# A change to a kernel

A Trainium2 kernel in raw Bass. Each change is traced through the code before it is run; then its result is given, and at the end why.

## The inputs

The reference program's inputs, by name, type and shape:

~~~text
x: float32 [8, 512, 256]
cond_256: float32 [8, 64]
L0_cond_q_right: float32 [4, 64]
L0_cond_spectral_gate: float32 [1, 1, 1, 64]
L0_ffn_W_in: float32 [256, 256]
L0_ffn_b_in: float32 [256]
L0_ffn_W_gate: float32 [256, 8]
L0_ffn_b_gate: float32 [8]
L0_ffn_W1: float32 [8, 256, 1024]
L0_ffn_b1: float32 [8, 1024]
L0_ffn_W2: float32 [8, 1024, 256]
L0_ffn_b2: float32 [8, 256]
L0_ffn_W_out: float32 [256, 256]
L0_ffn_b_out: float32 [256]
~~~

## The kernel

This version passes the check below. Parts that the changes do not touch are left out, as marked.

~~~python
import concourse.bass as bass
from concourse import mybir
from contextlib import ExitStack
def moe_program(nc, x, cond, q_right, gate, W_in, b_in, W_gate, b_gate, W1, b1, W2, b2, W_out, b_out, out):
    f32, f16, bf16, i32 = mybir.dt.float32, mybir.dt.float16, mybir.dt.bfloat16, mybir.dt.int32
    ALU, ACT, AX = mybir.AluOpType, mybir.ActivationFunctionType, mybir.AxisListType
    P = 128
    N, D = x.shape
    E, _, F = W1.shape
    KD, KF = D // P, F // P
    NT = N // P
    K = 2
    TS = 256
    H = TS // P
    NBIG = -((E * (TS - 1) - K * N) // TS)
    NUNIT = (K * N + E * (P - 1)) // P - NBIG * H
    NSTEP = NBIG + NUNIT
    NTILE = NBIG + (NUNIT + H - 1) // H
    NA = NBIG * H + NUNIT
    BROWS = NBIG * TS
    CH = D // 4
    NCOND = cond.shape[0]
    XG = 4
    NG = NT // XG
    NP = NT // 2
    LG = 2
# ... lines 27 to 32 stand in the diff
        def sb(name, shape, dt):
            return ctx.enter_context(nc.sbuf_tensor(name, shape, dt))
        def sem(name):
            return ctx.enter_context(nc.semaphore(name))
        bank = [ctx.enter_context(nc.psum_tensor(f"bank{i}", [P, 512], f32)) for i in range(8)]
        FB = [bank[i] for i in (0, 1, 6, 7)]
        XB = [bank[i] for i in (2, 3)]
# ... lines 40 to 43 left out
        ZB = [bank[i] for i in (0, 1, 4, 6, 5)]
        NZ = len(ZB)
        w1s = sb("w1s", [P, E, 2, KD, F], f16)
        w2s = sb("w2s", [P, E, 2, KF, D], f16)
        ident = sb("ident", [P, P], f32)
        ident16 = sb("ident16", [P, P], f16)
        ones = sb("ones", [P, P], f32)
        ones16 = sb("ones16", [P, P], f16)
        ones3 = sb("ones3", [3, P], bf16)
        before = sb("before", [P, P], f16)
        mask = sb("mask", [P, CH], f32)
        iota_row = sb("iota_row", [P, P], f32)
        iota_e = sb("iota_e", [P, E], f32)
        first_row = sb("first_row", [1, NSTEP], f32)
        t16 = sb("t16", [P, NT], f16)
        iota16 = sb("iota16", [P, P, 2], f16)
        widx = sb("widx", [P, K, 2], f32)
        dhalf = sb("dhalf", [P, 2 * K, NA], f32)
        dsum = sb("dsum", [P, NA], f32)
        pad_row = sb("pad_row", [P, NA], f32)
        scan_keep = sb("scan_keep", [P, E, NT], f32)
        qsrc = sb("qsrc", [P, 4 + NCOND + 1], f32)
        wgr = sb("wgr", [P, KD, E], f32)
        brow = sb("brow", [E * KF + KD, P], f32)
        bgr = sb("bgr", [1, E], f32)
        b2b = sb("b2b", [P, E, D], f32)
        boutb = sb("boutb", [P, D], f32)
        wout = sb("wout", [P, KD, D], f32)
# ... lines 72 to 79 left out
        bT = sb("bT", [P, E * KF + KD], f32)
        bg = sb("bg", [P, E], f32)
        front1 = w1s[:, 1:E].bitcast(f32).rearrange("p e l k f -> p (e l k f)")
        front2 = w2s[:, 1:E].bitcast(f32).rearrange("p e l k f -> p (e l k f)")
        def cut1(at, n, pattern, **sizes):
            return front1[:, at:at + n].rearrange(pattern, **sizes)
        def cut2(at, n, pattern, **sizes):
# ... lines 87 to 93 stand in the diff
        b3f = front1[0:3, 12544:12544 + 3 * D].rearrange("p (q d) -> p q d", q=3)
        b3r = front1[0:3, 13312:13312 + 3 * D // 2].bitcast(bf16).rearrange("p (q d) -> p q d", q=3)
        bin3 = front1[0:3, 13696:13696 + D].bitcast(bf16)
        xt_sb = cut2(0, NT * D, "p (i t k c) -> p i t k c", t=2, k=KD, c=P)
        xt_t = cut2(0, NT * D, "p (t k c) -> p t k c", k=KD, c=P)
        lgt = cut2(12256, LG * 4 * P, "p (g c) -> p g c", g=LG)
        TE = NT * E
        lg, dl, ex, pr, t3 = (cut2(8192 + i * TE, TE, "p (t e) -> p t e", t=NT) for i in range(5))
        oh = cut2(9472, K * TE, "p (k t e) -> p k t e", k=K, t=NT)
        ohs = cut2(9984, K * TE, "p (k t e) -> p k t e", k=K, t=NT)
        incl, sv = (cut2(10496 + i * TE, TE, "p (e t) -> p e t", e=E) for i in range(2))
        ohc = front2[:, 11008:11008 + NA * NT // 2].bitcast(f16).rearrange("p (b c q) -> p b c q", c=NA, q=2)
        m16 = sb("m16", [P, E, NT], f16)
        mx = sb("mx", [P, 6, NT], f32)
        route = sb("route", [P, K, NT], f32)
        cnt = sb("cnt", [P, 8, E], f32)
        small = sb("small", [P, 6, E], f32)
        cnti = sb("cnti", [P, 4, E], i32)
        order_i = sb("order_i", [P, E], i32)
        pre = sb("pre", [P, E, E], f32)
        pick = sb("pick", [P, E, E], f32)
        etmp = sb("etmp", [P, E, E], f32)
        slot = sb("slot", [P, K, NT], f32)
        sloti = sb("sloti", [P, 3, K, NT], i32)
        slot16 = sb("slot16", [P, 2, K, NT], f16)
        ptmp = sb("ptmp", [P, NA], f32)
        dmap = sb("dmap", [P, NA], f32)
        dst = sb("dst", [P, NA], i32)
        src = sb("src", [P, 2, NA], i32)
        tile_e = sb("tile_e", [1, NSTEP], i32)
        te = front2[0:1, 8192:8192 + 2 * NSTEP * E].rearrange("p (s a e) -> p s a e", s=2, a=NSTEP)
# ... lines 125 to 140 left out
        hf = sb("hf", [P, 1 + E], f32)
        hbr = sb("hbr", [P, 3, E], f32)
        h12 = sb("h12", [P, E, 2], f32)
        kk = sb("kk", [P, 6, E], f32)
        cbits = sb("cbits", [P, 3, 2, E], i32)
        b1p = sb("b1p", [P, E, KF], f32)
        b1sq = sb("b1sq", [P, E, KF], f32)
        zj = sb("zj", [P, 2 * D], bf16)
        RAW = KD * F
# ... lines 150 to 162 stand in the diff
        bpc = region[0:3, RR:RR + 2 * D].rearrange("p (s d) -> p s d", s=2)
        raw2 = region[:, RR + RAW:RR + 2 * RAW].rearrange("p (k d) -> p k d", k=KF)
        w1u = region[:, RR:RR + 2 * RAW].bitcast(f16).rearrange("p (s l k f) -> p s l k f", s=2, l=2, k=KD)
        ohb = region[:, 0:K * P * NT // 2].bitcast(f16).rearrange("p (k b c q) -> p k b c q", k=K, c=P, q=2)
        oha = region[:, 4096:4096 + K * NA * NT // 2].bitcast(f16).rearrange("p (k b c q) -> p k b c q", k=K, c=NA, q=2)
        CT = 2
        NS = NT // CT
        SF = CT * K * D
# ... lines 171 to 173 left out
        def pairs(i):
            at = fin1[:, i * SF:(i + 1) * SF] if i < NF1 else fin2[:, (i - NF1) * SF:(i - NF1 + 1) * SF]
            return at.rearrange("p (t k d) -> p t k d", t=CT, k=K)
# ... lines 177 to 179 left out
        XC = NT // 4
        xres = [region[:, (KF + 2 * KD) * TS:MU],
                w1s[:, 0].bitcast(f32).rearrange("p l k f -> p (l k f)"),
                w2s[:, 0].bitcast(f32).rearrange("p l k f -> p (l k f)"),
                region[:, RR + RAW:RR + 2 * RAW]]
        def residual(i):
            c, q = divmod(i, XC // CT)
            return xres[c][:, q * CT * D:(q + 1) * CT * D].rearrange("p (t d) -> p t d", t=CT)
# ... lines 188 to 191 left out
        s_w1, s_w2 = sem("w1_loaded"), sem("w2_loaded")
# ... lines 193 to 231 left out
        s_wsq = sem("weff_squared")
        s_sx = sem("z_scale_ready")
        s_zlo = sem("z_split")
        s_ho = sem("exponents_ready")
# ... lines 236 to 241 stand in the diff
        s_r0h, s_r0l = sem("first_rows_high"), sem("first_rows_low")
        s_mp = sem("mid_product")
        s_mf = sem("mid_relu")
        s_mh, s_mq = sem("mid_high"), sem("mid_split")
# ... lines 246 to 259 left out
        TH = NT // 2
        x_h, out_h, z_h = (a.rearrange("(h p t) d -> h p t d", h=2, p=P) for a in (x, out, zbuf))
        y_h = ybuf[0:K * N, :].rearrange("(h p t k) d -> h p t k d", h=2, p=P, k=K)
        def tokens(a, t, n):
            return a[t // TH][:, t % TH:t % TH + n]
        def quarter(j, i):
            if i < 2:
                return raw1[:, i, :], w1s[:, j, 0, i, :], w1s[:, j, 1, i, :], s12[:, j, 0:1].bitcast(f32)
            k = slice((i - 2) * KF // 2, (i - 1) * KF // 2)
            return tuple(a.rearrange("p k d -> p (k d)") for a in (raw2[:, k], w2s[:, j, 0, k], w2s[:, j, 1, k])
                         ) + (s12[:, j, 1:2].bitcast(f32),)
        def later(i, n):
            return not isinstance(i, int) or i >= n
        GT = (NBIG - 1) // E
# ... lines 274 to 277 left out
        def first_step(a):
            return a if a < NBIG else NBIG + (a - NBIG) * H
        def halves(a):
            return H if a < NTILE - 1 else NA - (NTILE - 1) * H
        def last_step(a):
            return first_step(a) + (0 if a < NBIG else halves(a) - 1)
        def place(v):
# ... lines 285 to 290 stand in the diff
            return mids[:, v % 2, l, b, :] if v < NBIG else midu[:, v % 2, l, b, :]
        def tiles(eng, step):
            for a in range(GT + 1):
                step(a, a % 2, 0, a - 1, (a + 2) // 2)
# ... lines 295 to 298 left out
            for a in range((E - 1) * GT + 1, NBIG):
# ... lines 300 to 303 left out
        def load_channels(eng, half):
            rows = slice(half * CH, (half + 1) * CH)
            with nc.allow_non_contiguous_dma(reason="a few hundred words, one per channel"):
                eng.dma_start(qsrc[rows, 4:4 + NCOND], cond.rearrange("c q -> q c")).then_inc(s_q, 16)
                eng.dma_start(qsrc[rows, 0:4], q_right.rearrange("c q -> q c")).then_inc(s_q, 16)
        def load_gate(eng, half):
            rows = slice(half * CH, (half + 1) * CH)
            with nc.allow_non_contiguous_dma(reason="one word per channel"):
                eng.dma_start(qsrc[rows, 4 + NCOND:5 + NCOND], gate.rearrange("c q -> q c")).then_inc(s_gt, 16)
        @block.sync
        def _(sp):
            load_channels(sp, 0)
            sp.dma_start(winr[:], W_in.rearrange("(k p) n -> p k n", p=P)).then_inc(s_win, 16)
            for g in range(NG):
                sp.dma_start(xin[:, g * XG:(g + 1) * XG], tokens(x_h, g * XG, XG)).then_inc(s_x[g], 16)
            sp.dma_start(wout[:], W_out.rearrange("(k p) n -> p k n", p=P)).then_inc(s_late, 16)
            sp.dma_start(boutb[:], b_out.partition_broadcast(P)).then_inc(s_late, 16)
            def load_w1(j):
# ... lines 322 to 328 stand in the diff
                    sp.wait_ge(s_wl, 4 * j)
# ... lines 330 to 335 stand in the diff
                if q == 2:
                    sp.wait_ge(s_yp, NBIG + H)
                if q == NS // 2 - 2:
                    sp.wait_ge(s_mp, 4 * (NSTEP - 1))
                for i in range(2 * q, 2 * q + 2):
# ... lines 341 to 347 stand in the diff
            sp.wait_ge(s_ord, 1)
            load_w1(0)
            load_w2(0)
            for i in range(2, NP):
                store_z(i)
            sp.wait_ge(s_f[H - 1], 16)
# ... lines 354 to 359 stand in the diff
                if a < NBIG and phase(a) == 2 and j < E:
                    load_w2(j)
                if NBIG + 1 <= a < NBIG + NS // 2 - 1:
                    load_residual(a - NBIG - 1)
            for q in range(NS // 2 - 2, NS // 2):
                load_residual(q)
            for p in range(2):
                sp.wait_ge(s_sc[p], sum(16 * halves(a) for a in range(p, NTILE, 2)))
            for i in range(2):
                sp.dma_start(pairs(i)[:, 0:1], tokens(y_h, i * CT, 1)).then_inc(s_y0[i], 16)
            for i in range(2, NS):
                sp.dma_start(pairs(i), tokens(y_h, i * CT, CT)).then_inc(s_yi[i], 16)
            sp.wait_ge(s_o, NS - 1)
            sp.dma_start(tokens(out_h, (NS - 2) * CT, CT), residual(NS - 2)).then_inc(s_st2, 16)
            for t in range(CT):
                sp.wait_ge(s_o, NS + t)
                sp.dma_start(tokens(out_h, (NS - 1) * CT + t, 1), residual(NS - 1)[:, t:t + 1]
                             ).then_inc(s_st2, 16)
            sp.wait_ge(s_st2, 16 * 3)
            sp.wait_ge(s_st, 16 * (NS - 2))
        @block.gpsimd
        def _(pool):
# ... lines 382 to 399 left out
            g.tensor_copy(ident16[:], ident[:])
# ... lines 401 to 406 left out
            g.iota(first_row[:, 0:NBIG], [[TS, NBIG]], base=0, channel_multiplier=0,
                   allow_small_or_imprecise_dtypes=True)
            g.iota(first_row[:, NBIG:NSTEP], [[P, NUNIT]], base=0, channel_multiplier=0,
                   allow_small_or_imprecise_dtypes=True)
            g.iota(t16[:], [[0, 2], [1, NT // 2]], base=1, channel_multiplier=NT // 2, allow_small_or_imprecise_dtypes=True)
            g.iota(iota16[:], [[1, P], [0, 2]], base=0, channel_multiplier=0, allow_small_or_imprecise_dtypes=True)
            g.iota(widx[:], [[1, K], [K * N // 2, 2]], base=0, channel_multiplier=0,
                   allow_small_or_imprecise_dtypes=True)
            g.iota(pad_row[:], [[P, NA]], base=K * N + 2, channel_multiplier=1,
                   allow_small_or_imprecise_dtypes=True)
            link(g.memset(scan_keep[:], 1.0))
            g.memset(scan_keep[:, :, 0:1], 0.0).then_inc(s_const, 1)
# ... lines 419 to 427 left out
            g.tensor_copy(bin3[:, 0:D], bpc[:, 0, :])
            g.tensor_copy(bin3[:, D:2 * D], bpc[:, 0, :]).then_inc(s_b3, 1)
            def table(j):
# ... lines 431 to 444 left out
                g.tensor_tensor(b1p[:, j, :], bT[:, 0:E * KF].rearrange("p (e c) -> p e c", e=E)[
                    :, bass.ds(e, 1), :].rearrange("p e c -> p (e c)"),
                    cbits[:, 2, 1, j:j + 1].bitcast(f32).to_broadcast([P, KF]), ALU.mult).then_inc(s_tab, 1)
            def gather(a):
                for h in range(halves(a)):
                    at = src[:, 1, a * H + h:a * H + h + 1]
                    g.indirect_dma_start(out=gx[:, a % 2, h, :], out_offset=None, in_=zbuf,
                                         in_offset=bass.IndirectOffsetOnAxis(ap=at, axis=0)
                                         ).then_inc(s_g[a % 2] if a else s_f[h], 16)
            def scatter(a):
                for h in range(halves(a)):
                    pool.wait_ge(s_ys, first_step(a) + 1 + (h if a >= NBIG else 0))
                    at = dst[:, a * H + h:a * H + h + 1]
                    g.indirect_dma_start(out=ybuf, out_offset=bass.IndirectOffsetOnAxis(ap=at, axis=0),
# ... lines 459 to 463 left out
            pool.wait_ge(s_ho, 1)
            table(0)
            for a in range(NTILE):
                if a + 2 < NTILE:
# ... lines 468 to 474 stand in the diff
                if a:
                    scatter(a - 1)
            scatter(NTILE - 1)
            for i in range(NS - 2):
                pool.wait_ge(s_o, i + 1)
                pool.dma_start(tokens(out_h, i * CT, CT), residual(i)).then_inc(s_st, 16)
        @block.scalar
        def _(act):
            s = nc.scalar
            load_channels(act, 1)
            act.dma_start(brow[0:E * KF, :], b1.rearrange("e (c p) -> (e c) p", p=P)).then_inc(s_brow, 16)
            act.dma_start(brow[E * KF:E * KF + KD, :], b_in.rearrange("(k p) -> k p", p=P)).then_inc(s_brow, 16)
# ... lines 487 to 494 left out
            def copy_xt(i):
                act.wait_ge(s_xtp, i + 1)
                s.activation(xt_sb[:, i].rearrange("p t k c -> p (t k c)"), TB[i % 2][:], ACT.Copy
                             ).then_inc(s_xt, 1)
            def exp(g):
                act.wait_ge(s_ml, g + 1)
                t = slice(g * LT, (g + 1) * LT)
# ... lines 502 to 508 stand in the diff
                s.activation(w1s[:, j, 0].rearrange("p k f -> p (k f)"), raw1.rearrange("p k f -> p (k f)"),
                             ACT.Square, accum_out=wss[:, 0:1]).then_inc(s_sq1, 1)
            def w2_squares(j):
                act.wait_ge(s_w2, 32 * (j + 1))
                s.activation(w2s[:, j, 0].rearrange("p k f -> p (k f)"), raw2.rearrange("p k f -> p (k f)"),
                             ACT.Square, accum_out=wss[:, 1:2]).then_inc(s_sq2, 1)
            def piece(j, i):
                act.wait_ge(s_s, j + 1)
                raw, high, _, scale = quarter(j, i)
                s.activation(high, raw, ACT.Copy, scale=scale).then_inc(s_wh, 1)
            def copy_logits(g):
                act.wait_ge(s_lgp, g + 1)
                s.activation(lgt[:, g], LB[g][:], ACT.Copy).then_inc(s_lgc, 1)
# ... lines 522 to 524 left out
            for i in range(NP // 2, NP):
# ... lines 526 to 528 left out
                if i == 9:
                    act.wait_ge(s_we, 1)
                    s.activation(zj[:], weff.rearrange("p k d -> p (k d)"), ACT.Square,
# ... lines 532 to 542 left out
            for i in range(4):
                piece(0, i)
            act.wait_ge(s_te, 1)
            act.wait_ge(s_ho, 1)
            act.wait_ge(s_r0p, 1)
# ... lines 548 to 554 stand in the diff
                s.activation(xsr[:, a % 2, :, rows],
                             XB[v % 2][:].bitcast(f16)[:, 0:2 * KD * n].rearrange("p (m t) -> p m t", m=2 * KD),
                             ACT.Copy).then_inc(s_xc, 1)
            def step(v):
                r = act.value_load(tile_e[0:1, v:v + 1], min_val=0, max_val=E - 1)
                n, j = cols(v), rank_of(v)
                if v < NBIG and (v == 0 or phase(v) == 0 and rank_of(v) > 0):
                    act.wait_ge(s_tab, j + 1)
                for b in range(4):
                    act.wait_ge(s_mp, v * 4 + (b + 1))
                    if v:
                        act.wait_ge(s_mq, v * 4 + (b - 3))
                    for c in range(2):
                        f = 2 * b + c
                        m = s.activation(midf[:, b, c * n:(c + 1) * n], FB[b][:, c * n:(c + 1) * n], ACT.Relu,
# ... lines 570 to 576 stand in the diff
                        w1_squares(j + 1)
                        w2_squares(j + 1)
                    if 0 < phase(v) < 3:
                        for i in range(2):
                            piece(j + 1, 2 * (phase(v) - 1) + i)
            for v in range(NSTEP):
                step(v)
            def copy_mix(i, par):
# ... lines 585 to 587 left out
                s.activation(zt[:, par].rearrange("p t k c -> p (t k c)"), bank[par][:], ACT.Copy).then_inc(s_zt, 1)
            def scale_first(i, par):
# ... lines 590 to 594 left out
                for t in range(CT):
                    if i < 2:
                        act.wait_ge(s_y0[i] if t == 0 else s_yi[i], 16)
                    s.activation(y1r[:, par, t, :], pairs(i)[:, t, 0, :], ACT.Copy,
                                 scale=route[:, 0, i * CT + t:i * CT + t + 1]).then_inc(s_y1, 1)
                if i >= 1:
                    copy_mix(i - 1, 1 - par)
            for p in range(2):
                act.wait_ge(s_sc[p], sum(16 * halves(a) for a in range(p, NTILE, 2)))
            for i in range(2):
                act.dma_start(pairs(i)[:, 1:2], tokens(y_h, i * CT + 1, 1)).then_inc(s_yi[i], 16)
# ... lines 606 to 608 left out
        def _(dve):
# ... lines 610 to 619 left out
            for at, n in ((1, 3), (7, 1), (9, 1), (14, 1)):
                v.memset(flat[:, at:at + n], -1.0)
            for rows, at, n in ((slice(0, CH), 17, 3), (slice(0, CH), 23, 1), (slice(CH, P), 18, 1),
                                (slice(CH, P), 21, 1)):
                last = v.memset(flat[rows, at:at + n], -1.0)
            link(last)
            dve.wait_ge(s_q, 16 * 4)
            def row(first, rows, r):
                t = qsrc[rows, first:first + 4].rearrange("p (c d) -> p c d", d=2)
                return t[:, ::(-1 if r & 2 else 1), ::(-1 if r & 1 else 1)]
            for half in range(2):
                rows = slice(half * CH, (half + 1) * CH)
                for k in range(2):
                    v.tensor_copy(lq[rows, k, :].rearrange("p (c d) -> p c d", d=2), row(4, rows, 2 * k + half))
# ... lines 634 to 655 left out
            v.tensor_copy(bT[:], bank[7][:, 0:E * KF + KD]).then_inc(s_bt, 1)
            dve.wait_ge(s_bt, 1)
            v.tensor_copy(binrep[:], bc(bT[:, E * KF:E * KF + KD].unsqueeze(2), [P, KD, P])).then_inc(s_rep, 1)
# ... lines 659 to 673 left out
            link(v.tensor_tensor(b1sq[:].rearrange("p e c -> p (e c)"), bT[:, 0:E * KF], bT[:, 0:E * KF], ALU.mult))
            link(v.tensor_tensor(binsq[:], bT[:, E * KF:E * KF + KD], bT[:, E * KF:E * KF + KD], ALU.mult))
# ... lines 676 to 683 left out
            def powers(j, at):
                dve.wait_ge(s_sp, j + 1)
                link(v.tensor_copy(wn[:, j], at))
# ... lines 687 to 697 left out
            def z_scale():
                dve.wait_ge(s_xm3, 1)
                v.tensor_copy(sqo[:, 1:1 + E], bank[5][:, 256:256 + E])
                link(v.tensor_scalar(zbd[:, 0:1], bank[5][:, 192:193], 2.0 * D, None, ALU.mult))
# ... lines 702 to 714 left out
            def expert_exponents():
                link(v.tensor_tensor(etmp[:], pick[:], bc(hf[:, 1:1 + E].unsqueeze(1), E8), ALU.mult))
# ... lines 717 to 719 left out
            def tile_ranks():
                v.tensor_tensor(cnt[:, 6, :], cnt[:, 4, :], small[:, 1, :], ALU.add)
                link(v.tensor_tensor(cnt[:, 7, :], small[:, 3, :], small[:, 2, :], ALU.add))
                for at, n, ends in ((0, NBIG, cnt[0:1, 6, :]), (NBIG, NUNIT, cnt[0:1, 7, :])):
                    last = v.tensor_tensor(te[:, 0, at:at + n], bc(first_row[:, at:at + n].unsqueeze(2), [1, n, E]),
                                           bc(ends.unsqueeze(1), [1, n, E]), ALU.is_ge)
                link(last)
                link(v.tensor_reduce(te[:, 1, :, 0], te[:, 0], AX.X, ALU.add))
# ... lines 728 to 734 stand in the diff
            dve.wait_ge(s_wg, 1)
            for g in range(LG):
                t = slice(g * LT, (g + 1) * LT)
                ie = bc(iota_e[:].unsqueeze(1), T3)
# ... lines 739 to 761 left out
                v.tensor_tensor(m16[:, :, t].rearrange("p e t -> p t e"), oh[:, 0, t], oh[:, 1, t], ALU.add
# ... lines 763 to 775 left out
            link(v.tensor_tensor_scan(incl[:].rearrange("p e t -> p (e t)"), scan_keep[:].rearrange("p e t -> p (e t)"),
                                      TB[0][:, E * NT:2 * E * NT], 0.0, ALU.mult, ALU.add))
            link(v.scalar_tensor_tensor(cnt[:, 0, :], incl[:, :, NT - 1], float(E), iota_e[:], ALU.mult, ALU.subtract))
# ... lines 779 to 781 left out
            link(v.tensor_tensor(pick[:], bc(iota_row[:, 0:E].unsqueeze(2), E8), bc(cnt[:, 1, :].unsqueeze(1), E8),
                                 ALU.is_equal))
            link(v.tensor_tensor(etmp[:], pick[:], bc(iota_row[:, 0:E].unsqueeze(1), E8), ALU.mult))
# ... lines 785 to 789 left out
            count = incl[:, :, NT - 1]
            link(v.tensor_copy(cnti[:, 0, :], count))
            v.tensor_scalar(small[:, 0, :], count, float(P - 1), None, ALU.add)
            link(v.tensor_scalar(cnti[:, 1, :], cnti[:, 0, :], K * N - TS, None, ALU.bitwise_and))
# ... lines 794 to 799 left out
            v.tensor_tensor(ohs[:, 0].rearrange("p t e -> p (t e)").rearrange("p (e t) -> p e t", e=E), sv[:],
                            bc(small[:, 1, :].unsqueeze(2), [P, E, NT]), ALU.is_ge)
            link(v.tensor_scalar(cnti[:, 3, :], cnti[:, 2, :], K * N - P, None, ALU.bitwise_and))
# ... lines 803 to 808 left out
            v.tensor_tensor(sv[:], sv[:], bc(cnt[:, 4, :].unsqueeze(2), [P, E, NT]), ALU.add)
            link(v.tensor_tensor(small[:, 5, :], small[:, 3, :], small[:, 4, :], ALU.add))
            over = ohs[:, 0].rearrange("p t e -> p (t e)").rearrange("p (e t) -> p e t", e=E)
            link(v.tensor_tensor(over, over, bc(small[:, 5, :].unsqueeze(2), [P, E, NT]), ALU.mult))
# ... lines 813 to 821 left out
            NB = NT // 2
            for k in range(K):
# ... lines 824 to 829 left out
                link(v.tensor_tensor(ohc[:], bc(iota16[:, 0:NA].unsqueeze(1), [P, NB, NA, 2]),
                                     bc(c.unsqueeze(2), [P, NB, NA, 2]), ALU.is_equal))
                z_low(8 + 3 * k)
                v.tensor_tensor(oha[:, k], ohc[:], bc(tt.unsqueeze(2), [P, NB, NA, 2]), ALU.mult).then_inc(s_oh, 1)
# ... lines 834 to 840 left out
            dve.wait_ge(s_ohp, K)
            found = bank[7][:, 0:2 * K * NA].rearrange("p (m c) -> p m c", m=2 * K)
            link(v.scalar_tensor_tensor(dhalf[:], found, 0.0, bc(widx[:].rearrange("p k h -> p (k h)").unsqueeze(2),
                                                                [P, 2 * K, NA]), ALU.is_gt, ALU.mult))
            link(v.tensor_reduce(ptmp[:], found.rearrange("p m c -> p c m"), AX.X, ALU.add))
            link(v.tensor_reduce(dsum[:], dhalf[:].rearrange("p m c -> p c m"), AX.X, ALU.add))
            link(v.scalar_tensor_tensor(dmap[:], ptmp[:], float(K), dsum[:], ALU.mult, ALU.add))
            link(v.scalar_tensor_tensor(ptmp[:], dmap[:], 0.0, pad_row[:], ALU.is_equal, ALU.mult))
            link(v.scalar_tensor_tensor(dst[:], dmap[:], -float(K), ptmp[:], ALU.add, ALU.add))
            link(v.tensor_scalar(src[:, 0, :], dmap[:], -float(K), 0.0, ALU.add, ALU.max))
            v.tensor_scalar(src[:, 1, :], src[:, 0, :], K.bit_length() - 1, None,
# ... lines 852 to 863 left out
            def y_out(v_):
# ... lines 865 to 867 left out
                if a >= 2:
                    dve.wait_ge(s_sc[a % 2], a // 2 * (16 * H))
                for h in range(H) if half is None else (half,):
                    o = h if half is None else 0
                    last = v.scalar_tensor_tensor(ysb[:, a % 2, h, :], YB[v_ % 2][:, o * D:(o + 1) * D],
                                                  cbits[:, 1, 1, bass.ds(r, 1)].bitcast(f32),
                                                  b2b[:, bass.ds(r, 1), :].rearrange("p e d -> p (e d)"),
                                                  ALU.mult, ALU.add)
                last.then_inc(s_ys, 1)
            def copy_w1(v_):
                u = v_ - NBIG
                if v_ < NSTEP:
# ... lines 880 to 884 left out
                    v.tensor_copy(w1u[:, u % 2].rearrange("p l k f -> p (l k f)"),
                                  w1s[:, bass.ds(r, 1)].rearrange("p e l k f -> p (e l k f)")
                                  ).then_inc(s_wu[u % 2], 1)
            def step(a):
                n, j = 2 * cols(a), rank_of(a)
                if NBIG - 2 <= a < NSTEP - 2:
                    ranks[a + 2] = rank_at(a + 2)
                for b in range(4):
                    dve.wait_ge(s_mf, a * 4 + (b + 1))
                    v.tensor_copy(mid_at(a, 0, b), midf[:, b, 0:n]).then_inc(s_mh, 1)
# ... lines 895 to 900 stand in the diff
                    for i in range(2):
                        piece(j + 1, 2 * (phase(a) - 1) + i)
                if a:
                    y_out(a - 1)
                else:
                    shares()
            def add_bias(i):
                dve.wait_ge(s_xf[i // 2], 16 * 2)
                v.tensor_tensor(residual(i), residual(i), bc(boutb[:].unsqueeze(1), [P, CT, D]), ALU.add
# ... lines 910 to 912 left out
            v.tensor_copy(xsr[:, 0, KD:2 * KD].rearrange("p m t -> p (m t)"), XB[1][:].bitcast(f16)[:, 0:KD * TS]
# ... lines 914 to 916 left out
            for a in range(NSTEP):
                step(a)
                if a >= NBIG - 2:
                    copy_w1(a + 2)
                i = a - NBIG - 2 * H - 2
                if 0 <= i < NS - NS // 4:
                    add_bias(i)
            y_out(NSTEP - 1)
            for i in range(NS - NS // 4, NS):
                add_bias(i)
            def finish(i, par):
                dve.wait_ge(s_op, i + 1)
                dve.wait_ge(s_xb, i + 1)
                v.tensor_tensor(residual(i), bank[2 + par][:].rearrange("p (t d) -> p t d", t=CT), residual(i),
                                ALU.add).then_inc(s_o, 1)
            def mix(i, par):
                if i >= 2:
                    dve.wait_ge(s_zp, i - 1)
                for t in range(CT):
                    dve.wait_ge(s_y1, i * CT + t + 1)
                    v.scalar_tensor_tensor(ztok[:, par, t, :], pairs(i)[:, t, 1, :],
                                                  route[:, 1, i * CT + t:i * CT + t + 1], y1r[:, par, t, :],
                                                  ALU.mult, ALU.add).then_inc(s_z, 1)
                if i >= 2:
                    finish(i - 2, par)
# ... lines 942 to 944 left out
            for t in range(CT):
                dve.wait_ge(s_op, NS + t)
                v.tensor_tensor(residual(NS - 1)[:, t], ENDB[t][:, 0:D], residual(NS - 1)[:, t], ALU.add
                                ).then_inc(s_o, 1)
        @block.tensor
        def _(pe):
            mm, tr = nc.tensor.matmul, nc.tensor.transpose
            NR = E * KF + KD
            pe.wait_ge(s_id, 1)
            for i in range(12):
                mm(bank[5][:, 0:P], ident[:], ident[:], start=True, stop=True)
            pe.wait_ge(s_brow, 16 * 2)
            tr(bank[7][:, 0:NR], brow[:], ident[0:NR, 0:NR]).then_inc(s_btp, 1)
            def x_pair(i):
# ... lines 959 to 962 left out
                for t in range(2):
                    for k in range(KD):
                        last = tr(TB[i % 2][:, (t * KD + k) * P:(t * KD + k + 1) * P],
                                  xin[:, 2 * i + t, k * P:(k + 1) * P], ident[:])
                last.then_inc(s_xtp, 1)
            def logits_half(g):
                pe.wait_ge(s_xt, (g + 1) * NP // 2)
                for k in range(KD):
                    for q in range(LQ4):
                        t = g * LT + q * (LT // LQ4)
                        last = mm(LB[g][q * (P // LQ4):(q + 1) * (P // LQ4), :], wg[:, k, :],
# ... lines 974 to 980 left out
            def z_pair(i):
                if i >= NZ:
                    pe.wait_ge(s_zlo, i - NZ + 1)
# ... lines 984 to 991 left out
            def rows_of_slots(k):
                pe.wait_ge(s_ohu, k + 1)
                pe.wait_ge(s_oh, k + 1)
                for t in range(NT):
                    half, i = divmod(t, NT // 2)
                    m = 2 * k + half
                    last = mm(bank[7][:, m * NA:(m + 1) * NA], ohb[:, k, t // 2, :, t % 2],
                              oha[:, k, t // 2, :, t % 2], start=(i == 0), stop=(i == NT // 2 - 1))
# ... lines 1000 to 1004 left out
            for ki in range(KD):
                for kj in range(KD):
                    mm(bank[1][:, ki * D:(ki + 1) * D], rt[:, kj, ki * P:(ki + 1) * P], winr[:, kj, :],
                       start=(kj == 0), stop=(kj == KD - 1))
            for kd in range(KD):
                for kj in range(KD):
                    last = mm(bank[6][:, kd * D:(kd + 1) * D], winr[:, kj, kd * P:(kd + 1) * P], rt[:, kj, :],
# ... lines 1012 to 1018 left out
            for ki in range(KD):
                for kd in range(KD):
                    mm(bank[7][:, 128 + ki * E:128 + (ki + 1) * E], wefft[:, kd, ki * P:(ki + 1) * P], wgr[:, kd, :],
                       start=(kd == 0), stop=(kd == KD - 1))
            pe.wait_ge(s_rep, 1)
            for kd in range(KD):
                mm(bank[7][:, 192:192 + E], binrep[:, kd, :], wgr[:, kd, :], start=(kd == 0), stop=False)
            mm(bank[7][:, 192:192 + E], ones[0:1, :], bgr[:], start=False, stop=True).then_inc(s_wgp, 1)
            for i in range(5, 8):
                x_pair(i)
            def norms(j, at):
                pe.wait_ge(s_sq1, j + 1)
                pe.wait_ge(s_sq2, j + 1)
                mm(at, ones[:], wss[:], start=True, stop=True).then_inc(s_sp, 1)
# ... lines 1033 to 1040 left out
            tr(bank[5][0:1, 0:P], xmax[:, NG + 1:NG + 2], ident[:]).then_inc(s_xm1, 1)
# ... lines 1042 to 1048 left out
            mm(bank[5][:, 256:256 + E + 2], ones[:], bss[:], start=True, stop=True)
            mm(bank[5][:, 192:193], ones[0:1, :], xtop[:], start=True, stop=True).then_inc(s_xm3, 1)
            for i in range(2, NP):
                z_pair(i)
                if i == 2:
                    pe.wait_ge(s_m, LG)
                    m_et = m16[:].rearrange("p e t -> p (e t)")
                    mm(TB[0][:, 0:E * NT], before[:], m_et, start=True, stop=True)
                    mm(TB[0][:, E * NT:2 * E * NT], ones16[:], m_et, start=True, stop=True).then_inc(s_rank, 1)
# ... lines 1058 to 1061 left out
            def w1_at(e, l, k, c):
                return w1s[:, bass.ds(e, 1), l, k, c * P:(c + 1) * P].rearrange("p e f -> p (e f)")
            def w2_at(e, l, c):
                return w2s[:, bass.ds(e, 1), l, c, :].rearrange("p e f -> p (e f)")
            def turn_tile(par, count):
                pe.wait_ge(s_g[par], count * (16 * H))
# ... lines 1068 to 1088 stand in the diff
                    for c in range(2):
# ... lines 1090 to 1113 stand in the diff
                    for c in range(2):
                        o = FB[b][:, c * P:(c + 1) * P]
                        f = slice((2 * b + c) * P, (2 * b + c + 1) * P)
                        for k in range(KD):
                            mm(o, w1u[:, u % 2, 0, k, f], xs[:, par, 0, k, rows], start=(k == 0), stop=False)
                            mm(o, w1u[:, u % 2, 0, k, f], xs[:, par, 1, k, rows], start=False, stop=False)
                            last = mm(o, w1u[:, u % 2, 1, k, f], xs[:, par, 0, k, rows], start=False,
                                      stop=(k == KD - 1))
                    last.then_inc(s_mp, 1)
                    if b == 1 and v + 1 < NSTEP:
                        turn_unit(v + 1)
            def second_unit(v, e):
                pe.wait_ge(s_ys, v - 1)
                for b in range(4):
                    pe.wait_ge(s_mq, v * 4 + (b + 1))
                    for c in range(2):
                        f = 2 * b + c
                        for l, w in ((0, 0), (1, 0), (0, 1)):
                            last = mm(YB[v % 2][:, 0:D], midu[:, v % 2, l, b, c * P:(c + 1) * P], w2_at(e, w, f),
                                      start=(f == 0 and l == 0 and w == 0), stop=(f == KF - 1 and w == 1))
                last.then_inc(s_yp, 1)
            def second_layer(a, par, e):
                if later(a, 2):
                    pe.wait_ge(s_ys, a - 1)
                for b in range(4):
                    pe.wait_ge(s_mq, a * 4 + (b + 1))
                    for c in range(2):
                        f = 2 * b + c
                        for l, w in ((0, 0), (1, 0), (0, 1)):
                            for h in range(H):
                                last = mm(YB[par][:, h * D:(h + 1) * D],
                                          mids[:, par, l, b, c * TS + h * P:c * TS + (h + 1) * P], w2_at(e, w, f),
                                          start=(f == 0 and l == 0 and w == 0 and h == 0),
                                          stop=(f == KF - 1 and w == 1), skip_group_check=True)
                last.then_inc(s_yp, 1)
            def expert(a):
                return pe.value_load(tile_e[0:1, bass.ds(a, 1)], min_val=0, max_val=E - 1)
            def tile(a, par, g, t, turns):
                e = expert(a)
                if isinstance(a, int) and a == 0 or t == 0:
                    pe.wait_ge(s_wl, g * 4 + 2)
                split = not isinstance(a, int) or g + 1 < E
                first_layer(a, par, e, turns, g + 1 if t == 1 and split else None, g + 2 if t == 2 and split else None)
                if later(a, 1):
                    last = expert(a - 1)
                    if isinstance(a, int) and a == 1 or t == 1:
                        pe.wait_ge(s_wl, g * 4 + 4)
                    second_layer(a - 1, 1 - par, last)
            for h in range(H):
# ... lines 1163 to 1169 stand in the diff
            for v in range(NBIG, NSTEP):
                first_unit(v)
                if v == NBIG:
                    second_layer(v - 1, (v - 1) % 2, expert(v - 1))
                else:
                    second_unit(v - 1, expert(v - 1))
            second_unit(NSTEP - 1, expert(NSTEP - 1))
            def project(i, par):
# ... lines 1178 to 1180 left out
                for t in range(CT):
                    for k in range(KD):
                        last = mm(bank[2 + par][:, t * D:(t + 1) * D], zt[:, par, t, k, :], wout[:, k, :],
                                  start=(k == 0), stop=(k == KD - 1))
                last.then_inc(s_op, 1)
            def mix_t(i, par):
                if i >= 2:
                    pe.wait_ge(s_zt, i - 1)
                for t in range(CT):
                    pe.wait_ge(s_z, i * CT + t + 1)
                    for k in range(KD):
                        last = tr(bank[par][:, (t * KD + k) * P:(t * KD + k + 1) * P],
                                  ztok[:, par, t, k * P:(k + 1) * P], ident[:])
                last.then_inc(s_zp, 1)
                if i >= 1:
                    project(i - 1, 1 - par)
# ... lines 1197 to 1199 left out
            for t in range(CT):
                for k in range(KD):
                    last = mm(ENDB[t][:, 0:D], zt[:, (NS - 1) % 2, t, k, :], wout[:, k, :], start=(k == 0),
# ... lines 1203 to 1206 left out
def kernel(**inputs):
# ... lines 1208 to 1213 left out
    for name in _ARGS:
# ... lines 1215 to 1220 left out
        args.append(nc.dram_tensor(f"in_{name}", a.shape, _mybir.dt.from_np(a.dtype), kind="ExternalInput").ap())
    shape = _np.shape(inputs['x'])
    out = nc.dram_tensor("out_0", (shape[0] * shape[1], shape[2]), _mybir.dt.float32, kind="ExternalOutput").ap()
# ... lines 1224 to 1226 left out
~~~

## The check

Each version is built for the chip and then run in the instruction-level simulator with its race detector on. The run must end, and the outputs must be finite and agree with the reference within bounds. A version can fail by a data race, a semaphore race, a deadlock, NaN or inf, wrong values, a read of memory that it has not written, or a refusal by the build. The simulator fills memory that was never written with NaN and refuses most reads of bytes that still belong to an earlier tile. The race detector takes semaphore waits and drains, with what follows from them, as order. Queue order serves between TensorE's matmuls and transposes, except in the row-tile case below; on another engine it does not order a compute instruction's write after an earlier compute instruction's read, whatever the distance. It also counts as data races, when nothing orders them, two engines on one PSUM bank and 32-partition quadrant, reads included; two matmuls from different row tiles of one tiling mode into one bank and quadrant; and two Pool instructions in which different Q7 cores both read or both write the same 16 partitions, the cores being counted from each operand's start partition. A wait on an engine's compute instruction covers its earlier compute instructions. Most reads of SBUF or PSUM bytes last written under another tensor's name are refused, padding included.

## Change 1, to the kernel above

~~~diff
--- before.py
+++ after.py
@@ -27,6 +27,7 @@
     LQ4 = 4
     LT = NT // LG
     zbuf = nc.dram_tensor("z_by_token", (N, 2 * D), f16, kind="Internal").ap()
+    rowbuf = nc.dram_tensor("rows_by_slot", (2 * TS, 2 * D), f16, kind="Internal").ap()
     ybuf = nc.dram_tensor("y_by_choice", (K * N + NA * P, D), f32, kind="Internal").ap()
     ctx = ExitStack()
     with ctx:
@@ -87,7 +88,7 @@
             return front2[:, at:at + n].rearrange(pattern, **sizes)
         xin = cut1(0, NT * D, "p (t d) -> p t d", t=NT)
         zst = cut1(0, NT * D, "p (s c) -> p s c", s=NP).bitcast(f16).rearrange(
-            "p s (t l d) -> p s t l d", t=2, l=2)
+            "p s (c l k) -> p s c l k", c=2 * P, l=2)
         rt, weff, wefft = (cut1(10240 + i * KD * D, KD * D, "p (k d) -> p k d", k=KD) for i in range(3))
         binrep = cut1(11776, KD * P, "p (k d) -> p k d", k=KD)
         winr = cut1(12032, KD * D, "p (k d) -> p k d", k=KD)
@@ -150,13 +151,17 @@
         region = sb("region", [P, (3 * KF + 2 * KD) * TS + 4 * H * D + 2 * RAW], f32)
         midf = region[:, 0:KF * TS].rearrange("p (b c) -> p b c", b=4)
         xs = region[:, KF * TS:(KF + 2 * KD) * TS].bitcast(f16).rearrange("p (s l k t) -> p s l k t", s=2, l=2, k=KD)
+        xsv = region[:, KF * TS:(KF + 2 * KD) * TS].bitcast(f16).rearrange("p (s j l k i) -> p s j l k i", s=2, j=4 * H, l=2, k=KD)
         xsr = region[:, KF * TS:(KF + 2 * KD) * TS].bitcast(f16).rearrange("p (s m t) -> p s m t", s=2, m=2 * KD)
         mids = region[:, (KF + 2 * KD) * TS:(3 * KF + 2 * KD) * TS].bitcast(f16).rearrange(
             "p (s l b c) -> p s l b c", s=2, l=2, b=4)
         MU = (2 * KF + 2 * KD) * TS
+        gq = region[:, (2 * KF + 2 * KD) * TS:(2 * KF + 2 * KD) * TS + 2 * H * D].bitcast(f16).rearrange(
+            "p (s j c) -> p s j c", s=2, j=4 * H)
         midu = region[:, MU:MU + KF * TS].bitcast(f16).rearrange("p (s l b c) -> p s l b c", s=2, l=2, b=4)
         RG = (3 * KF + 2 * KD) * TS
         gx = region[:, RG:RG + 2 * H * D].bitcast(f16).rearrange("p (s h d) -> p s h d", s=2, h=H)
+        gxv = gx.rearrange("p s h (c m) -> p s h c m", m=2 * KD)
         ysb = region[:, RG + 2 * H * D:RG + 4 * H * D].rearrange("p (s h d) -> p s h d", s=2, h=H)
         RR = RG + 4 * H * D
         raw1 = region[:, RR:RR + RAW].rearrange("p (k f) -> p k f", k=KD)
@@ -236,6 +241,9 @@
         s_tab = sem("tables_ready")
         s_rte = sem("shares_ready")
         s_g = [sem(f"rows_gathered{i}") for i in range(2)]
+        s_bw = [sem(f"rows_bounced_out{i}") for i in range(2)]
+        s_br = [sem(f"rows_bounced_in{i}") for i in range(2)]
+        s_xv = sem("rows_turned")
         s_xp, s_xc = sem("rows_transposed"), sem("turned_rows_copied")
         s_f = [sem(f"first_rows_gathered{i}") for i in range(H)]
         s_r0p = sem("first_rows_transposed")
@@ -285,6 +293,8 @@
             return (v, None) if v < NBIG else (NBIG + (v - NBIG) // H, (v - NBIG) % H)
         def rows_done(a):
             return 16 * (H * ((a + 1) // 2 - 1) + halves(a))
+        def turned(v):
+            return 1 if v == 1 else v - NBIG + 2
         def cols(v):
             return TS if v < NBIG else P
         def mid_at(v, l, b):
@@ -322,7 +332,7 @@
                 e = sp.value_load(order_i[0:1, j:j + 1], min_val=0, max_val=E - 1)
                 if j:
                     sp.wait_ge(s_wl, 4 * j - 2)
-                sp.dma_start(raw1[:], W1[bass.ds(e, 1)].rearrange("e (k p) f -> p (e k) f", p=P)).then_inc(s_w1, 16)
+                sp.dma_start(raw1[:], W1[bass.ds(e, 1)].rearrange("e (p k) f -> p (e k) f", p=P)).then_inc(s_w1, 16)
             def load_w2(j):
                 e = sp.value_load(order_i[0:1, j:j + 1], min_val=0, max_val=E - 1)
                 if j:
@@ -330,6 +340,18 @@
                 sp.dma_start(raw2[:], W2[bass.ds(e, 1)].rearrange("e (k p) f -> p (e k) f", p=P)).then_inc(s_w2, 16)
                 sp.dma_start(b2b[:, j, :], b2[bass.ds(e, 1), :].rearrange("e d -> (e d)").partition_broadcast(P)
                              ).then_inc(s_w2, 16)
+            def bounce(a):
+                sp.wait_ge(s_g[a % 2], rows_done(a))
+                if a >= 4:
+                    sp.wait_ge(s_br[a % 2], 64 * (a // 2 - 1))
+                rows = rowbuf[a % 2 * TS:(a % 2 + 1) * TS, :]
+                sp.dma_start(rows.rearrange("(h p) d -> p h d", h=H), gx[:, a % 2]).then_inc(s_bw[a % 2], 16)
+                sp.wait_ge(s_bw[a % 2], 16 * (a // 2))
+                if a >= 4:
+                    sp.wait_ge(s_xv, a - 3)
+                for q in range(4):
+                    sp.dma_start(gq[32 * q:32 * (q + 1), a % 2],
+                                 rows.rearrange("(j i) (q c) -> q i j c", j=4 * H, q=4)[q]).then_inc(s_br[a % 2], 16)
             def load_residual(q):
                 if q == 0:
                     sp.wait_ge(s_yp, NBIG)
@@ -341,7 +363,7 @@
                     sp.dma_start(residual(i), tokens(x_h, i * CT, CT)).then_inc(s_xf[q], 16)
             def store_z(i):
                 sp.wait_ge(s_zlo, i + 1)
-                sp.dma_start(tokens(z_h, 2 * i, 2), zst[:, i].rearrange("p t l d -> p t (l d)")
+                sp.dma_start(tokens(z_h, 2 * i, 2), zst[:, i].rearrange("p (t c) l k -> p t (c l k)", t=2)
                              ).then_inc(s_zst, 16)
             for i in range(2):
                 store_z(i)
@@ -354,6 +376,8 @@
             load_w1(1)
             load_w2(1)
             for a in range(NTILE):
+                if a + 2 < NBIG:
+                    bounce(a + 2)
                 j = rank_of(a) + 2
                 if a < NBIG and phase(a) == 1 and j < E:
                     load_w1(j)
@@ -468,7 +492,10 @@
                     if a == 0:
                         pool.wait_ge(s_r0p, 1)
                     else:
-                        pool.wait_ge(s_xp, last_step(a))
+                        if a == 1 or a >= NBIG:
+                            pool.wait_ge(s_xp, turned(last_step(a)))
+                        else:
+                            pool.wait_ge(s_bw[a % 2], 16 * (a // 2))
                     gather(a + 2)
                 if a < NBIG and phase(a) == 2 and rank_of(a) + 1 < E:
                     table(rank_of(a) + 1)
@@ -502,7 +529,7 @@
                 s.activation(ex[:, t], dl[:, t], ACT.Exp).then_inc(s_exp, 1)
             def z_out(i):
                 act.wait_ge(s_zpr, i + 1)
-                s.activation(zst[:, i, :, 0, :], ZB[i % NZ][:].rearrange("p (t d) -> p t d", t=2), ACT.Copy,
+                s.activation(zst[:, i, :, 0, :], ZB[i % NZ][:].rearrange("p (c k) -> p c k", k=KD), ACT.Copy,
                              scale=sx[:, 0:1].bitcast(f32)).then_inc(s_zc, 1)
             def w1_squares(j):
                 act.wait_ge(s_w1, 16 * (j + 1))
@@ -548,7 +575,7 @@
             s.activation(xsr[:, 0, 0:KD].rearrange("p m t -> p (m t)"), XB[0][:].bitcast(f16)[:, 0:KD * TS], ACT.Copy
                          ).then_inc(s_r0h, 1)
             def copy_rows(v):
-                act.wait_ge(s_xp, v)
+                act.wait_ge(s_xp, turned(v))
                 a, half = place(v)
                 n = cols(v)
                 rows = slice(0, TS) if half is None else slice(half * P, (half + 1) * P)
@@ -570,7 +597,7 @@
                                          bias=b1p[:, bass.ds(r, 1), f:f + 1].rearrange("p e c -> p (e c)"),
                                          scale=cbits[:, 0, 1, bass.ds(r, 1)].bitcast(f32))
                     m.then_inc(s_mf, 1)
-                    if b == 1 and v + 1 < NSTEP:
+                    if b == 1 and (v == 0 or NBIG <= v + 1 < NSTEP):
                         copy_rows(v + 1)
                 if v < NBIG and j + 1 < E:
                     if phase(v) == 0:
@@ -728,7 +755,7 @@
                 v.tensor_scalar(tile_e[:], te[:, 1, :, 0], float(E - 1), None, ALU.min).then_inc(s_te, 1)
             def z_low(i):
                 dve.wait_ge(s_zc, i + 1)
-                v.scalar_tensor_tensor(zst[:, i, :, 1, :], ZB[i % NZ][:].rearrange("p (t d) -> p t d", t=2),
+                v.scalar_tensor_tensor(zst[:, i, :, 1, :], ZB[i % NZ][:].rearrange("p (c k) -> p c k", k=KD),
                                        sx[:, 0:1].bitcast(f32), zst[:, i, :, 0, :], ALU.mult, ALU.subtract
                                        ).then_inc(s_zlo, 1)
             T3 = [P, LT, E]
@@ -895,6 +922,10 @@
                     dve.wait_ge(s_mh, a * 4 + (b + 1))
                     v.tensor_tensor(mid_at(a, 1, b), midf[:, b, 0:n], mid_at(a, 0, b),
                                     ALU.subtract).then_inc(s_mq, 1)
+                    if b == 1 and 2 <= a + 1 < NBIG:
+                        dve.wait_ge(s_br[(a + 1) % 2], 64 * ((a + 1) // 2))
+                        v.transpose(xsv[:, (a + 1) % 2].rearrange("p j l k i -> p j (l k) i"),
+                                    gq[:, (a + 1) % 2].rearrange("p j (c m) -> p j m c", m=2 * KD)).then_inc(s_xv, 1)
                     if a < NBIG and b == 2 and phase(a) == 1 and j + 1 < E:
                         powers(j + 1, XB[a % 2][:, 0:2])
                 if a < NBIG and 0 < phase(a) < 3 and j + 1 < E:
@@ -1068,21 +1099,25 @@
                 for h in range(H):
                     for m in range(2 * KD):
                         last = tr(XB[par][:].bitcast(f16)[:, m * TS + h * P:m * TS + (h + 1) * P],
-                                  gx[:, par, h, m * P:(m + 1) * P], ident16[:])
+                                  gxv[:, par, h, :, m], ident16[:])
                 last.then_inc(s_xp, 1)
             def turn_unit(v):
                 a, h = place(v)
                 pe.wait_ge(s_g[a % 2], rows_done(a))
                 for m in range(2 * KD):
                     last = tr(XB[v % 2][:].bitcast(f16)[:, m * P:(m + 1) * P],
-                              gx[:, a % 2, h, m * P:(m + 1) * P], ident16[:])
+                              gxv[:, a % 2, h, :, m], ident16[:])
                 last.then_inc(s_xp, 1)
             def first_layer(a, par, e, count, rank=None, read=None):
                 if isinstance(a, int) and a == 0:
                     pe.wait_ge(s_r0h, 1)
                     pe.wait_ge(s_r0l, 1)
+                elif isinstance(a, int) and a == 1:
+                    pe.wait_ge(s_xc, 1)
                 else:
-                    pe.wait_ge(s_xc, a)
+                    pe.wait_ge(s_xv, a - 1)
+                early = isinstance(a, int) and a < 2
+                rows = [xs[:, par, l, k, :] if early else xsv[:, par, :, l, k, :] for l in range(2) for k in range(KD)]
                 for b in range(4):
                     if later(a, 1):
                         pe.wait_ge(s_mf, a * 4 + (b - 3))
@@ -1090,24 +1125,23 @@
                         o = FB[b][:, c * TS:(c + 1) * TS]
                         for k in range(KD):
                             w = w1_at(e, 0, k, 2 * b + c)
-                            mm(o, w, xs[:, par, 0, k, :], start=(k == 0), stop=False)
-                            mm(o, w, xs[:, par, 1, k, :], start=False, stop=False)
-                            last = mm(o, w1_at(e, 1, k, 2 * b + c), xs[:, par, 0, k, :], start=False,
-                                      stop=(k == KD - 1))
+                            mm(o, w, rows[k], start=(k == 0), stop=False)
+                            mm(o, w, rows[KD + k], start=False, stop=False)
+                            last = mm(o, w1_at(e, 1, k, 2 * b + c), rows[k], start=False, stop=(k == KD - 1))
                     last.then_inc(s_mp, 1)
                     if b == 1:
                         if rank is not None:
                             norms(rank, XB[par][:, 0:2])
                         if read is not None:
                             pe.wait_ge(s_s, read)
+                        if isinstance(a, int) and a == 0:
+                            turn_tile(1, count)
                         if isinstance(a, int) and a == NBIG - 1:
                             turn_unit(NBIG)
-                        else:
-                            turn_tile(1 - par, count)
             def first_unit(v):
                 u, par = v - NBIG, place(v)[0] % 2
                 rows = slice(place(v)[1] * P, (place(v)[1] + 1) * P)
-                pe.wait_ge(s_xc, v)
+                pe.wait_ge(s_xc, turned(v))
                 pe.wait_ge(s_wu[u % 2], u // 2 + 1)
                 for b in range(4):
                     pe.wait_ge(s_mf, v * 4 + (b - 3))
@@ -1163,7 +1197,7 @@
                 pe.wait_ge(s_f[h], 16)
                 for m in range(2 * KD):
                     at = m % KD * TS + h * P
-                    last = tr(XB[m // KD][:].bitcast(f16)[:, at:at + P], gx[:, 0, h, m * P:(m + 1) * P], ident16[:])
+                    last = tr(XB[m // KD][:].bitcast(f16)[:, at:at + P], gxv[:, 0, h, :, m], ident16[:])
             last.then_inc(s_r0p, 1)
             pe.wait_ge(s_te, 1)
             tiles(pe, tile)
~~~

### Trace

1. Hunks in order.
 - `rowbuf`: new Internal DRAM tensor, 2·TS rows of 2·D f16.
 - `zst`: relabelled to channel-interleaved `(c l k)`.
 - `xsv` is a block view of `xs`, `gq` is a new window of `region` at (2KF+2KD)·TS, and `gxv` is a strided view of `gx`.
 - Semaphores `s_bw[2]`, `s_br[2]`, `s_xv`; helper `turned`.
 - `load_w1`: channel order `(p k)`.
 - `bounce(a)` on sync: gx → rowbuf → gq. `store_z` is reshaped. Sync's tile loop calls `bounce(a + 2)`.
 - Pool's wait before `gather` moves to `s_bw` for a = 2..NBIG-1.
 - `z_out` and `z_low` write interleaved. `copy_rows` waits on `turned(v)` and runs only for tile 1 and for the units.
 - DVE: `v.transpose` from gq into xsv at b == 1.
 - PE: turns use `gxv`; `first_layer` waits on `s_xc` or `s_xv` and reads `rows`; only tiles 0 and 1 and the units are turned on PE.

2. Sizes. H = 2. One `TB` bank of 512 f32 holds 2·KD·P columns, so KD = 2 and D = 256. Four FB banks with two chunks `f = 2 * b + c` each give KF = 8. `xs` holds 2KD·TS = 1024 f32 = 2048 f16 = s2·l2·k2·t256. `xsv` has j = 8, l = 2, k = 2, so i = 2048/(2·8·4) = 32. `gq` holds 2·H·D = 1024 f32 = 2048 f16, and c = 2048/(2·8) = 128 = 32 channels × 4 m. The shapes agree.

3. Is the channel permutation consistent? `z_out` takes `"p (c k)"`, so channel d = c·2 + k, and `zst` stores it at c·4 + l·2 + k. `gxv[..., m]` with m = l·KD + k picks 128 values of c. W1 now has channel p·2 + k on partition p, slot k. Contraction pairs partition c, slot k on both sides. The square norms do not depend on that order. This closes on `"e (p k) f -> p (e k) f"`.

4. Does the 32×32 transpose give the right rows? The load puts on partition 32q+i, block j, the 128 elements of chunk q of row 32j+i. The input view is [p, 8, 4, 32] with c innermost; the output is [p, 8, 4, 32] with i innermost. Block (j, m) then sends (32q+i, c) to (32q+c, i), that is, channel index 32q+c and token 32j+i. VectorE transposes within 32×32 blocks from SBUF to SBUF, as the Trainium skill states for the VectorE transpose path. Both operands are f16 in SBUF and start at partition 0. Nothing in the shapes is wrong.

5. Which bytes is `gq`? The line is `gq = region[:, (2 * KF + 2 * KD) * TS:...+ 2 * H * D]`: start (16+4)·256 = 5120, end 6144 f32. Compare the neighbours:
 - `mids = region[:, (KF + 2 * KD) * TS:(3 * KF + 2 * KD) * TS]`: f32 3072..7168, 8192 f16 as s2·l2·b4·c512. Slot s = 0 is 3072..5120 and slot s = 1 is 5120..7168.
 - Within s = 1, l = 0 occupies 5120..6144, each b taking 256 f32.
 - `MU` = 5120, so `midu` also begins there.
 Thus `gq[:, 0]` (5120..5632) is `mids[:, 1, 0, 0:2]`, and `gq[:, 1]` (5632..6144) is `mids[:, 1, 0, 2:4]`. Both bounce slots lie in the high mid half of odd tiles.

6. Is that storage in use while bounces run? `mid_at(v, l, b)` returns `mids[:, v % 2, l, b, :]` for v < NBIG. Tiles 1, 3, 5 and so on therefore write 5120..6144 by `v.tensor_copy(mid_at(a, 0, b), midf[:, b, 0:n])` on DVE, and PE reads it in `second_layer(a, par, e)` with par = 1. It is live on every odd big tile, and bounces fill tiles 2..NBIG-1.

7. Does a wait order the first bounce against DVE's tile 1? Sync at a = 0 runs `bounce(2)`: it waits `s_g[0]` ≥ rows_done(2) = 16·(2·0+2) = 32, stores to rowbuf, waits `s_bw[0]` ≥ 16, and then issues four loads into `gq[:, 0]`. `if a >= 4` skips the `s_xv` wait. Pool issued gather(2) after `s_r0p`. No wait here names DVE's tile 1 work.
 On DVE, step(1) at b = 0 waits `s_mf` ≥ 5 and writes mids[:, 1, 0, 0]; at b = 1 it writes mids[:, 1, 0, 1]. Only afterwards comes `dve.wait_ge(s_br[(a + 1) % 2], 64 * ((a + 1) // 2))`, here `s_br[0]` ≥ 64.
 `s_mf` comes from ScalarE, whose tile 1 needs PE's first_layer(1), gated on `s_xc` ≥ 1, itself from gather(1). None of these carries `s_br[0]`. The DMA writes and the DVE writes hit the same bytes with no order either way.

8. Does a later wait repair it for the other tiles? `bounce(3)` fills `gq[:, 1]` = mids[:, 1, 0, 2:4] after gather(3), which needs `s_xp` ≥ 1 only. DVE's step(1) writes those bytes at b = 2 and 3, and PE reads them in second_layer(1) during tile 2. `bounce(4)` waits `s_xv` ≥ 1, set at step(1) b == 1, while second_layer(1) reads mids[:, 1, 0, 0:2] later. So reads race as well, and even a lucky order loses either gathered rows or mid values.

9. Remaining places. Reuse of gx: gather(4) waits `s_bw[0]` ≥ 16, posted after the store read gx. Reuse of rowbuf: bounce(4) waits `s_br[0]` ≥ 64. Writing xsv slot 0 at step(1): `s_mf` ≥ 6 follows tile 1's products, and PE matmuls complete in program order, so tile 0's reads of it are over. Counts: `turned(1)` = 1 and `turned(NBIG)` = 2, matching turn_tile(1) then turn_unit(NBIG). Liveness: `s_xv` ≥ 1 for tile 2 is raised in step(1), which needs `bounce(2)`, issued in sync's first trip before any tile-loop weight load. No cycle appears.

10. Weighing. Layout, counts and liveness hold. The placement of `gq` on slot 1 of `mids` does not: sync's DMA into it and DVE's mid writes for tile 1 are unordered on every schedule. Wrong values would follow too, but the race is expected to be reported first. The forecast is a data race.

Verdict before the run: it fails with a data race (chance of passing: 4 in 100).

### Result

The version failed with a data race.

~~~text
RaceCondition: Single-core race (core 0)
WRITE(region) without proper synchronization with prior op WRITE(region) that updates rows_bounced_in0 to 16, but this WRITE only waited on rows_bounced_in0 >= 0. The prior op is SDMA packets on HWDGE queue of SP (qSPDynamicHW) engines 0,1,2,3,4,5,6,7,8,9,10,11,12,13,14,15 (#36 on engine 0).
Prior Instruction I-170 :  SP DMACopy wait:S[rows_bounced_out0]>=16 out=[dt.float16@region_set+10240:[[26624, 32], [128, 8], [1, 128]]] in=[dt.float16@rows_by_slot_set:[[512, 32], [16384, 8], [1, 128]]] queue=qSPDynamicHW mode=Copy oob_is_err=True cce_op=AluOpType.bypass single_packet=False ant_dge_precooked=True  update:S[rows_bounced_in0]+=16
Current Instruction I-5877 : DVE TensorCopy wait:S[mid_relu]>=5 out=[dt.float16@region_set+10240:[[26624, 128], [1, 512]]] in=[dt.float32@region_set:[[13312, 128], [1, 512]]]  update:S[mid_high]++1
~~~

## Trying a fix

Steps 5 to 7 found this: offset 10240 f16 is f32 5120, I-170 is `bounce(2)` loading `gq[:, 0]`, and I-5877 is tile 1's `mid_at` copy after `s_mf` ≥ 5. `gq` needs idle bytes; the stored `gx` slot has exactly that size, if Pool regathers after `s_xv`.

~~~diff
--- before.py
+++ after.py
@@ -157,5 +157,5 @@
             "p (s l b c) -> p s l b c", s=2, l=2, b=4)
         MU = (2 * KF + 2 * KD) * TS
-        gq = region[:, (2 * KF + 2 * KD) * TS:(2 * KF + 2 * KD) * TS + 2 * H * D].bitcast(f16).rearrange(
+        gq = region[:, (3 * KF + 2 * KD) * TS:(3 * KF + 2 * KD) * TS + 2 * H * D].bitcast(f16).rearrange(
             "p (s j c) -> p s j c", s=2, j=4 * H)
         midu = region[:, MU:MU + KF * TS].bitcast(f16).rearrange("p (s l b c) -> p s l b c", s=2, l=2, b=4)
@@ -496,5 +496,5 @@
                             pool.wait_ge(s_xp, turned(last_step(a)))
                         else:
-                            pool.wait_ge(s_bw[a % 2], 16 * (a // 2))
+                            pool.wait_ge(s_xv, a - 1)
                     gather(a + 2)
                 if a < NBIG and phase(a) == 2 and rank_of(a) + 1 < E:
~~~

The loads now overwrite rows whose store `s_bw` has completed, and no mid lies there. Tile a's transpose raises `s_xv` to a - 1, so the next gather into that slot follows its read. That transpose precedes the `y_out` for which Pool's previous scatter already waits, so no cycle is added. No space is added. What remains is the transpose itself and the strided operands, which the first race may have kept from running. Chance of passing: 80 in 100.

The patched version passed the check.

The pass confirms that a slot of `gx` can hold the reloaded rows until the transpose has read them. It cures the fault and keeps the bounce and the transpose. By the code, the move of `gq` alone is the cure: the `s_xv` wait in Pool adds no order, since Pool's previous scatter already waited past the same transpose. The `s_xv` wait in `bounce` adds none either, as the gather implies it. The two edits were not tested apart, and the patched version was not run on a chip.

## Why change 1 failed

The rule is the one the check applies: when an engine and a DMA write the same bytes, semaphore waits or drains, with what follows from them, must order the two, for example a wait before the engine's write, direct or through other waits, on that DMA's increment, or the DMA being issued after such a wait on the engine's write. The Trainium skill's DMA page likewise names the completion semaphore as what orders later work after a DMA, so on a chip too the two writes may land in either order. Before the change there was no `gq`, and during the big tiles only `mids` used that range.

The trace in hindsight. Steps 5 and 7 decided the case, and the message confirms both.

Step 8 overreaches in "even a lucky order loses either gathered rows or mid values". That holds for `bounce(2)` and `bounce(4)`. For `bounce(3)`, slot 1 is transposed at step(2), which writes `mids` slot 0, so a landing after `second_layer(1)` has read b = 2, 3 could lose nothing.

The races of later bounces with reads of `mids`, also named there, are gone from the patched version. Its pass also answers the doubts about the transpose and the strided operands, in the simulator only. Step 9's reuse of `gx` after `s_bw` was right for the failing version; in the patched version the slot is busy until `s_xv`.

To carry over. When a change carves a new buffer as a window of a shared tensor, work out its word range and compare it with every other window live in the same tiles, slot by slot, before reading the waits.
